# A change to a kernel

A Trainium2 kernel in raw Bass. Each change is traced through the code before it is run; then its result is given, and at the end why.

## The kernel

This version passes the check below. Parts that the changes do not touch are left out, as marked.

~~~python
from contextlib import ExitStack
import numpy as np
import concourse.bass as bass
from concourse import mybir
F32 = mybir.dt.float32
F32R = mybir.dt.float32r
BF16 = mybir.dt.bfloat16
I32 = mybir.dt.int32
U32 = mybir.dt.uint32
U16 = mybir.dt.uint16
ALU = mybir.AluOpType
ACT = mybir.ActivationFunctionType
AX = mybir.AxisListType
P = 128
# ... lines 15 to 22 left out
def done(n):
    return n + (1 + LEAD)
def freed(n, depth):
    return n + (1 + LEAD - depth)
def build_layer(nc, x, src, dst, Wq, bq, Wv, bv, Wg, bg, gamma, beta, out):
    N, D = x.shape
    E = src.shape[0]
    B = D // P
    TILES = -(-N // P)
    FULL = N // P
# ... lines 33 to 39 stand in the diff
    BATCH = 6
    AHEAD = 12
    COLS = GROUPS * P
    LN_EPS = 1e-5
    NORM_EPS = 1e-10
    QV_STEPS, COS_STEPS, SIN_STEPS, OUT_STEPS = 3, 4, 6, 4
    QV_LOOPS, COS_LOOPS, SIN_LOOPS = FULL // 3, FULL // 4, FULL // 6
    OUT_LOOPS = FULL // 4
    COS_SEQ = QV_LOOPS + 1
# ... lines 49 to 55 stand in the diff
    turned_x = nc.dram_tensor("turned_x", [TILES * P, 2 * D], F32).ap()
    ctx = ExitStack()
    with ctx:
        def sb(name, shape, dt):
            return ctx.enter_context(nc.sbuf_tensor(name, shape, dt))
        def sem(name):
            return ctx.enter_context(nc.semaphore(name))
        def bank(name):
            return ctx.enter_context(nc.psum_tensor(name, [P, D], F32))
        nodes = sb("nodes", [P, TILES * D], F32)
        weights = sb("weights", [P, 4, B, D], F32R)
        split = sb("split", [P, 8, D], F32R)
        rows = sb("rows", [P, 4, D], F32R)
        operands = sb("operands", [P, 8, D], F32R)
        stage = sb("stage", [P, 6, D], F32)
        own_rows = sb("own_rows", [P, D], F32)
        combine = sb("combine", [P, D], F32)
        bias = sb("bias", [P, 2, D], F32)
# ... lines 74 to 81 left out
        ident = sb("ident", [P, P], F32)
# ... lines 83 to 86 left out
        dinv = sb("dinv", [P, TILES], F32)
# ... lines 88 to 92 left out
        sums = sb("sums", [P, B, 4], F32R)
# ... lines 94 to 99 left out
        banks = [bank(f"bank{n}") for n in range(8)]
        gcn_banks = banks[0:2]
        edge_banks = banks[6], banks[7], banks[0], banks[4]
        sum_rows = stage[0:4, 2, :]
        turned_banks = banks[2], banks[7]
        ln_eps = small[:, 15:16]
        part = lambda n, w=COLS: nodes[:, n * COLS:n * COLS + w]
        dst_nat = part(0).bitcast(I32)
        src_nat = part(1).bitcast(I32)
        src_f = part(2)
# ... lines 110 to 120 stand in the diff
        col = misc[:, 80:88]
# ... lines 122 to 138 stand in the diff
        g_hi, g_lo = split[:, 0:4, :], split[:, 4:8, :]
        hi_ring = [split[:, n, :] for n in range(SPLIT)]
        row_ring = [split[:, SPLIT + n, :] if n < 5 else rows[:, n - 5, :] for n in range(RING)]
        def plain(ap):
            return ap.bitcast(F32)
        def tile_of(ap, t, w=D):
# ... lines 145 to 150 stand in the diff
        for name in (
# ... lines 152 to 158 stand in the diff
            "q_kept", "angle_ready", "cos_sin_ready", "m_summed", "m_hi", "moment_ready",
            "moment_hi", "sums_kept", "sums_turned", "cs_rounded", "o_products", "o_hi", "o_norm_ready", "o_stats1", "o_squared1", "o_squared2",
            "o_final", "o_scaled2", "dve_chain", "edges_f", "ident_ready", "raw_split",
            "edges_turned", "edges_kept", "limits_ready", "limits_turned", "ranges_ready",
            "ranges_turned", "schedule_ready", "dst_staged", "bins_used", "bins_ready", "g_x_split",
            "degrees_summed", "dinv_ready", "chunk_hot", "chunk_split",
            "extra_split", "gcn_summed", "v_summed", "spread_step", "extremes_turned",
            "factor_spread", "cs_split", "o_split", "o_normed", "o_root1", "o_stats2",
            "o_root2", "variance_linked", "factors_linked", "norm_linked", "mix_linked",
            "affine_linked", "o_factors_linked", "g_raw_loaded", "q_raw_loaded", "v_raw_loaded",
# ... lines 169 to 175 stand in the diff
        mv_loaded = [sem(f"mv_loaded{n}") for n in range(2)]
        ox_loaded = [sem(f"ox_loaded{n}") for n in range(2)]
        oc_loaded = [sem(f"oc_loaded{n}") for n in range(4)]
        o_stored = [sem(f"o_stored{n}") for n in range(4)]
        block = ctx.enter_context(nc.Block())
        def wait_apart(eng, semaphore, value):
            value = eng.to_reg(value) if not isinstance(value, int) else value
            eng.wait_ge(s["setup_done"], 1)
# ... lines 184 to 202 left out
        def _(sp):
            sp.wait_ge(s["pads_set"], 1)
            for ap, nat, arrived in ((dst, dst_nat, s["dst_loaded"]), (src, src_nat, s["src_loaded"])):
# ... lines 206 to 209 left out
                             ap[0:whole * P].rearrange("(g p e) -> p g e", p=P, e=P)).then_inc(arrived, 16)
                sp.dma_start(view[0:left, GROUPS - 1, :],
# ... lines 212 to 225 stand in the diff
            sp.dma_start(bias[:, 0, :], row(bq)).then_inc(s["bias_loaded"], 16)
            sp.dma_start(bias[:, 1, :], row(bv)).then_inc(s["bias_loaded"], 16)
            sp.dma_start(bias_raw, row(bg)).then_inc(s["bias_loaded"], 16)
            def xt_view(t):
                return dram_rows(turned_x, t, P).rearrange("p (l d) -> p l d", d=D)
            def xt_store(t):
# ... lines 232 to 253 stand in the diff
                sp.dma_start(own_rows[:, :], dram_rows(table, seq, P)).then_inc(s["own_loaded"], 16)
            def combine_load(seq):
                sp.wait_ge(s["combined_stored"], seq * 16)
                sp.dma_start(combine[:, :], dram_rows(values, seq, P)).then_inc(s["combine_loaded"], 16)
# ... lines 258 to 296 left out
            def out_loads(i, j, r):
# ... lines 298 to 300 left out
                sp.dma_start(stage[:, 2 + j, :], dram_rows(combined, n, P)).then_inc(oc_loaded[j], 16)
                sp.wait_ge(s["o_stats2"], freed(n, 2))
                sp.dma_start(stage[0:r, j % 2, :], dram_rows(x, n, r)).then_inc(ox_loaded[j % 2], 16)
# ... lines 304 to 311 left out
            out_loads(OUT_LOOPS, 0, TAIL)
            sp.wait_ge(o_stored[0], 16 * (OUT_LOOPS + 1))
            for j in range(1, OUT_STEPS):
                sp.wait_ge(o_stored[j], 16 * OUT_LOOPS)
        @block.gpsimd
# ... lines 317 to 330 stand in the diff
            pool.iota(first_node[:, :], pattern=[[P, TILES]], base=0, channel_multiplier=0,
                      allow_small_or_imprecise_dtypes=True)
            pool.memset(zero_bf[:, :], 0.0).then_inc(s["consts_set"], 1)
            pool.sem_inc(s["chunk_indexed"], LEAD)
            pool.sem_inc(s["extra_indexed"], LEAD)
            pool.wait_ge(s["setup_done"], 1)
            pool.wait_ge(s["table_written"], 16 * TILES)
            extras_done = pool.alloc_register("pool_extras")
            pool.reg_mov(extras_done, 0)
            def gather_tile(seq):
# ... lines 341 to 343 left out
                if seq >= 2:
                    pool.wait_ge(s["chunk_hot"], done(chunk_number(seq - 2, PER_TILE - 1)))
                pool.tensor_copy(dst_slots[:, at:at + PER_TILE], dst_cols[:, bass.ds(first, PER_TILE)])\
                    .then_inc(s["dst_staged"], 1)
                for k in range(PER_TILE):
                    if k % BATCH == 0:
                        wait_apart(pool, s["chunk_rounded"], freed(chunk_number(seq, k + BATCH - 1), PER_TILE))
# ... lines 351 to 374 left out
        def _(act):
            for name in ("g_x_hi", "g_kept", "chunk_rounded", "q_rect", "q_root",
                         "q_kept", "m_hi", "o_hi", "o_root1", "o_root2", "o_scaled2"):
                act.sem_inc(s[name], LEAD)
            extras_done = act.alloc_register("act_extras")
            act.reg_mov(extras_done, 0)
            def round_weight(n, name, hi):
                act.wait_ge(s[name], 16)
                act.copy(hi, raws[n]).then_inc(s["raw_rounded"], 1)
            round_weight(0, "g_raw_loaded", g_hi)
            def g_step(t, n, r):
                turned = banks[1 + n][:, :].rearrange("p (b c) -> p b c", c=P)[:, :, 0:r]
                x_hi = operands[:, t % 4, :].rearrange("p (b c) -> p b c", c=P)[:, :, 0:r]
                act.wait_ge(s["g_x_turned"], done(t))
                act.wait_ge(s["g_summed"], freed(t, 4))
                act.wait_ge(xt_stored[t % 4], t // 4 * 16)
# ... lines 391 to 417 stand in the diff
                act.wait_ge(s["chunk_summed"], freed(n, SPLIT))
                act.copy(hi_ring[k % SPLIT], plain(row_ring[k % RING])).then_inc(s["chunk_rounded"], 1)
            def extra_chunks(seq, surplus):
                with act.If(surplus > 0):
                    first, end = surplus_range(act, seq)
                    with act.Fori(first + PER_TILE, end):
# ... lines 424 to 426 left out
                        act.copy(extra_hi[:, :], plain(extra_row[:, :])).then_inc(s["extra_rounded"], 1)
                        act.reg_add(extras_done, extras_done, 1)
            def store_combined(seq):
                if exists(seq):
                    act.wait_ge(s["gcn_combined"], done(seq))
                    act.dma_start(dram_rows(combined, seq, P), combine[:, :]).then_inc(s["combined_stored"], 16)
            def v_store(t, j):
                act.wait_ge(s["v_kept"], done(t))
                act.dma_start(dram_rows(values, t, P), stage[:, 3 + j, :]).then_inc(v_stored[j], 16)
# ... lines 436 to 545 left out
        def _(dve):
# ... lines 547 to 572 left out
            for n, ap in enumerate((dst_cols, src_cols)):
                dve.wait_ge(s["edges_turned"], 2 * n + 1)
                dve.tensor_copy(ap[:, 0:B * P], edge_banks[2 * n][:, :]).then_inc(s["edges_kept"], 1)
                dve.wait_ge(s["edges_turned"], 2 * n + 2)
                dve.tensor_copy(ap[:, B * P:COLS], edge_banks[2 * n + 1][:, 0:COLS - B * P]).then_inc(s["edges_kept"], 1)
# ... lines 578 to 585 left out
            dve.memset(row_sum[:, :], 0.0).then_inc(s["columns_ready"], 1)
            dve.wait_ge(s["raw_rounded"], 1)
            dve.tensor_tensor(g_lo, raws[0], plain(g_hi), ALU.subtract).then_inc(s["raw_split"], 1)
            nat = dst_f.rearrange("p (g e) -> p g e", e=P)
            wide = [P, TILES, GROUPS]
            across = lambda ap: ap.unsqueeze(1).to_broadcast(wide)
# ... lines 592 to 654 stand in the diff
                x_lo = operands[:, 4 + t % 4, :].rearrange("p (b c) -> p b c", c=P)[:, :, 0:r]
                dve.wait_ge(s["g_x_hi"], done(t))
                dve.tensor_tensor(x_lo, turned, plain(x_hi), ALU.subtract).then_inc(s["g_x_split"], 1)
# ... lines 658 to 681 stand in the diff
                    dve.wait_ge(s["dst_staged"], seq + 1)
                dve.wait_ge(s["chunk_summed"], freed(n, SPLIT))
                dve.tensor_scalar(one_hot[:, k % SPLIT, :], node_id[:, :], float(seq * P),
                                  column(dst_slots, seq % 2 * PER_TILE + k), ALU.add, ALU.is_equal)\
# ... lines 686 to 689 left out
            def add_own(seq):
                dve.wait_ge(s["combine_loaded"], seq * 16 + 16)
                dve.wait_ge(s["own_loaded"], seq * 16 + 16)
                dve.scalar_tensor_tensor(combine[:, :], own_rows[:, :], column(dinv, seq), combine[:, :],
                                         ALU.mult, ALU.add).then_inc(s["own_added"], 1)
# ... lines 695 to 832 left out
            def o_split(n, slot):
# ... lines 834 to 908 left out
        def _(pe):
            for name in ("g_x_turned", "g_summed", "bins_used", "chunk_summed", "gcn_summed",
                         "v_summed", "q_summed", "m_summed", "o_turned", "o_normed", "o_products"):
                pe.sem_inc(s[name], LEAD)
            pe.sem_inc(s["extra_summed"], LEAD)
            extras_done = pe.alloc_register("pe_extras")
            pe.reg_mov(extras_done, 0)
            def products(out_ap, pairs, start, stop):
                for n, ((a_hi, a_lo), (b_hi, b_lo)) in enumerate(pairs):
                    pe.matmul(out_ap, a_hi, b_hi, start=start and n == 0, stop=False, skip_group_check=True)
                    pe.matmul(out_ap, a_hi, b_lo, start=False, stop=False, skip_group_check=True)
                    last = pe.matmul(out_ap, a_lo, b_hi, start=False, stop=stop and n == len(pairs) - 1,
                                     skip_group_check=True)
                return last
            pe.wait_ge(s["consts_set"], 3)
            pe.wait_ge(s["edges_f"], 2)
            for n, source in enumerate((dst_f, src_f)):
                for g in range(GROUPS):
                    last = pe.transpose(edge_banks[2 * n + g // B][:, g % B * P:(g % B + 1) * P],
                                        source[:, g * P:(g + 1) * P], ident[:, :])
                    if g in (B - 1, GROUPS - 1):
# ... lines 930 to 941 stand in the diff
                              start=True, stop=True)
                    pe.matmul(banks[7][0:1, 2 * TILES:3 * TILES], col[0:TILES, 3:4], ident[0:TILES, 0:TILES],
                              start=True, stop=True).then_inc(s["ranges_turned"], 1)
            def turn(bank_, x_in, r):
# ... lines 946 to 959 stand in the diff
                pairs = [((operands[:, t % 4, b * P:b * P + r], operands[:, 4 + t % 4, b * P:b * P + r]),
                          (g_hi[:, b, :], g_lo[:, b, :])) for b in blocks]
                return products(banks[3 + n][0:r, :], pairs, blocks[0] == 0, blocks[-1] == B - 1)
# ... lines 963 to 985 stand in the diff
                    pe.wait_ge(s["gcn_combined"], freed(seq, 2))
                pe.wait_ge(s["chunk_split"], done(chunk_number(seq, k)))
                pe.matmul(gcn_banks[seq % 2][:, :], one_hot[:, slot, :], hi_ring[slot], start=k == 0, stop=False,
                          skip_group_check=True)
                pe.matmul(gcn_banks[seq % 2][:, :], one_hot[:, slot, :], row_ring[k % RING], start=False, stop=False,
                          skip_group_check=True).then_inc(s["chunk_summed"], 1)
            def end_tile(seq, surplus):
                with pe.If(surplus > 0):
                    first, end = surplus_range(pe, seq)
                    with pe.Fori(first + PER_TILE, end):
                        had = pe.snap(extras_done)
                        pe.wait_ge(s["extra_split"], had + 1)
                        pe.matmul(gcn_banks[seq % 2][:, :], extra_hot[:, :], extra_hi[:, :], start=False, stop=False,
                                  skip_group_check=True)
                        pe.matmul(gcn_banks[seq % 2][:, :], extra_hot[:, :], extra_row[:, :], start=False, stop=False,
                                  skip_group_check=True).then_inc(s["extra_summed"], 1)
                        pe.reg_add(extras_done, extras_done, 1)
# ... lines 1003 to 1009 stand in the diff
                if at == 0:
                    pe.wait_ge(x_loaded[j], t // QV_STEPS * 16 + 16)
                    pe.wait_ge(s["v_kept"], freed(t, QV_STEPS))
                    pe.wait_ge(s["q_biased"], freed(t, QV_STEPS))
# ... lines 1014 to 1021 left out
                    x_product(banks[5 + j], j, [3], 0).then_inc(s["q_summed"], 1)
# ... lines 1023 to 1028 stand in the diff
                    for j in range(steps):
                        if i > 0:
                            qv_step(i * QV_STEPS + j, j, k - 6 * j)
                    if k == AHEAD:
                        surplus = surplus_of(pe, i)
# ... lines 1034 to 1041 stand in the diff
            pe.wait_ge(s["spread_step"], 1)
            pe.matmul(banks[3][0:1, 0:P], small[:, 0:1], ident[:, :], start=True, stop=True)
            pe.matmul(banks[3][0:1, P:2 * P], small[:, 1:2], ident[:, :], start=True, stop=True)\
# ... lines 1045 to 1048 left out
            def m_products(sweep, slot, t, r, blocks):
                f = operands[0:r, 4 * slot, :], operands[0:r, 4 * slot + 1, :]
                v = operands[0:r, 4 * slot + 2, :], operands[0:r, 4 * slot + 3, :]
                for b in blocks:
                    f_b = f[0][:, b * P:(b + 1) * P], f[1][:, b * P:(b + 1) * P]
                    if sweep == 0 and b == 0:
                        pe.matmul(banks[7][0:4, :], cs[0:r, t, :], f[0], start=False, stop=False,
                                  skip_group_check=True)
                    if sweep == 0 and b == 1:
                        pe.matmul(banks[7][0:2, :], cs[0:r, t, 0:2], f[1], start=False, stop=False,
                                  skip_group_check=True)
                    last = products(banks[3 + b][:, :], [(f_b, v)], False, False)
                return last
            def m_rounds(sweep, loops, steps, seq0, span):
# ... lines 1063 to 1066 left out
                for i in range(0, loops):
                    for k in range(PER_TILE):
                        for j in range(steps):
# ... lines 1070 to 1072 left out
                            if 0 <= at < span:
                                blocks = [at] if span == 4 else ([0, 1], [2], [3])[at]
                                last = m_products(sweep, (j + sweep) % 2, i * steps + j, P, blocks)
# ... lines 1076 to 1081 left out
                pe.wait_ge(s["m_split"], done(FULL + sweep * TILES))
                m_products(sweep, sweep, FULL, TAIL, range(B)).then_inc(s["m_summed"], 1)
            pe.wait_ge(s["v_kept"], done(FULL))
            pe.wait_ge(s["q_biased"], done(FULL))
# ... lines 1086 to 1090 left out
            for b in range(B):
                last = pe.matmul(banks[2][:, 2 * b:2 * b + 2], sum_rows[:, b * P:(b + 1) * P], both_parts[:, :],
                                 start=True, stop=True)
            last.then_inc(s["sums_turned"], 1)
            pe.wait_ge(s["moment_ready"], 4)
            m_rounds(1, SIN_LOOPS, SIN_STEPS, SIN_SEQ, 3)
            def o_turn(n, slot):
                pe.wait_ge(s["o_split"], freed(n, 2))
                pe.wait_ge(s["o_norm_ready"], freed(n, 2))
                turn(turned_banks[slot], tile_of(nodes, n), P).then_inc(s["o_turned"], 1)
# ... lines 1101 to 1114 stand in the diff
                return products(banks[3 + 2 * slot + which][:, :], pairs, blocks[0] == 0, blocks[-1] == B - 1)
            def out_round(i, steps):
                for k in range(PER_TILE if steps > 1 else 4):
                    for j in range(steps):
                        n, at, slot = i * OUT_STEPS + j, k - 4 * j, j % 2
                        if at == 0:
                            if steps > 1:
# ... lines 1122 to 1131 stand in the diff
                            o_product(1, slot, [2, 3]).then_inc(s["o_products"], 1)
                    if steps > 1 and k == AHEAD:
# ... lines 1134 to 1138 left out
            pe.wait_ge(s["moment_split"], 8)
# ... lines 1140 to 1158 left out
~~~

## The check

Each version is built for the chip and then run in the instruction-level simulator with its race detector on. The run must end, and the outputs must be finite and agree with the reference within bounds. A version can fail by a data race, a semaphore race, a deadlock, NaN or inf, wrong values, a read of memory that it has not written, or a refusal by the build. The simulator fills memory that was never written with NaN and refuses most reads of bytes that still belong to an earlier tile.

## Change 1, to the kernel above

~~~diff
--- before.py
+++ after.py
@@ -33,7 +33,11 @@
     TAIL = N - FULL * P
     CHUNKS = -(-E // P)
     GROUPS = -(-CHUNKS // P)
-    HIST = -(-CHUNKS // TILES)
+    HIST = 18
+    HALF = (10, 8)
+    UNITS = -(-CHUNKS // HIST)
+    HIST_TILES = -(-UNITS // 2)
+    SCALED = HIST_TILES + 4
     PER_TILE = 18
     RING = 9
     SPLIT = 3
@@ -49,7 +53,7 @@
     SIN_SEQ = COS_SEQ + COS_LOOPS
     OUT_SEQ = SIN_SEQ + SIN_LOOPS
     assert B == 4 and TAIL and FULL == 48 and OUT_SEQ + OUT_LOOPS == TILES
-    assert HIST * TILES <= COLS and CHUNKS + PER_TILE <= COLS and PER_TILE % RING == 0 == PER_TILE % BATCH
+    assert HIST * UNITS <= COLS and CHUNKS + PER_TILE <= COLS and PER_TILE % RING == 0 == PER_TILE % BATCH
     table = nc.dram_tensor("scaled_g", [TILES * P, D], F32).ap()
     values = nc.dram_tensor("values", [TILES * P, D], F32).ap()
     combined = nc.dram_tensor("gcn_plus_values", [TILES * P, D], F32).ap()
@@ -110,11 +114,13 @@
         dst_i = part(3).bitcast(I32)
         mod_i = part(4).bitcast(I32)
         div_i = part(5).bitcast(I32)
-        late = 25 * D
+        bias_raw = nodes[:, 12 * D:13 * D]
+        counter = nodes[:, 26 * D:26 * D + HALF[0] * 64].bitcast(BF16).rearrange("p (j c) -> p j c", c=HALF[0])
+        degrees = nodes[:, 31 * D:31 * D + P]
+        late = 44 * D
         dst_f = nodes[:, late:late + COLS]
         neg = nodes[:, late + COLS:late + 2 * COLS]
-        misc = nodes[:, late + 2 * COLS:late + 3 * COLS]
-        bias_raw = nodes[:, late + 3 * COLS:late + 3 * COLS + D]
+        misc = nodes[:, late + 2 * COLS:late + 2 * COLS + 600]
         chunk_id = misc[:, 0:GROUPS]
         limit = misc[:, 8:8 + TILES]
         ext = misc[:, 64:64 + 2 * GROUPS]
@@ -122,17 +128,15 @@
         lim_lo = misc[:, 96:96 + TILES]
         lim_hi = misc[:, 160:160 + TILES]
         grid = misc[:, 256:256 + TILES * GROUPS].rearrange("p (t g) -> p t g", g=GROUPS)
-        dst_mod = nodes[:, 47 * D:47 * D + COLS]
+        dst_mod = combine[:, :].bitcast(BF16)[:, 0:COLS]
         dst_div = own_rows[:, :].bitcast(BF16)[:, 0:COLS]
-        HALF = (-(-HIST // 2), HIST // 2)
         mod_hot = [stage[:, 2:6, :].rearrange("p a d -> p (a d)")[:, h * HALF[0] * 64:(h + 1) * HALF[0] * 64]
-                   .bitcast(BF16).rearrange("p (c j) -> p c j", j=P) for h in range(2)]
+                   .bitcast(BF16).rearrange("p (j c) -> p j c", c=HALF[0]) for h in range(2)]
         DIVW = TILES + 1
         div_base = 2 * HALF[0] * 64
         div_hot = [stage[:, 2:6, :].rearrange("p a d -> p (a d)")
                    [:, div_base + h * HALF[0] * DIVW // 2:div_base + (h + 1) * HALF[0] * DIVW // 2]
-                   .bitcast(BF16).rearrange("p (c j) -> p c j", j=DIVW) for h in range(2)]
-        iota_bf = sb("iota_bf", [P, P], BF16)
+                   .bitcast(BF16).rearrange("p (j c) -> p j c", c=HALF[0]) for h in range(2)]
         zero_bf = sb("zero_bf", [P, P], BF16)
         raws = [nodes[:, (32 + n * B) * D:(32 + (n + 1) * B) * D].rearrange("p (k n) -> p k n", n=D)
                 for n in range(3)]
@@ -145,6 +149,13 @@
             return ap[:, t * w:(t + 1) * w] if isinstance(t, int) else ap[:, bass.ds(t * w, w)]
         def dram_rows(ap, t, r):
             return ap[t * P:t * P + r, :] if isinstance(t, int) else ap[bass.ds(t * P, r), :]
+        def rows_of(t):
+            return TAIL if t == FULL else P
+        WIDE = 28
+        def x_slot(t):
+            return t % 2 if t < WIDE else t % 4
+        def x_loads_until(t):
+            return sum(x_slot(u) == x_slot(t) for u in range(t + 1))
         def column(ap, c):
             return ap[:, c:c + 1] if isinstance(c, int) else ap[:, bass.ds(c, 1)]
         s = {}
@@ -152,7 +163,7 @@
             "setup_done", "pads_set", "dst_loaded", "src_loaded", "bias_loaded", "g_x_turned",
             "g_scaled", "table_written", "own_added", "own_loaded", "combined_stored",
             "combine_loaded", "m_split", "v_kept", "q_biased", "rows_bias_loaded",
-            "moment_split", "o_turned", "consts_set", "columns_ready", "chunk_indexed", "extra_indexed",
+            "moment_split", "o_turned", "consts_set", "columns_ready", "bias_summed", "degrees_flat", "degrees_turned", "chunk_indexed", "extra_indexed",
             "chunk_rounded", "chunk_summed", "extra_landed", "extra_summed", "raw_rounded",
             "g_summed", "g_x_hi", "g_kept", "degrees_kept", "root_taken", "extra_rounded",
             "gcn_combined", "q_summed", "q_rect", "q_stats", "q_root", "q_scaled",
@@ -169,7 +180,7 @@
         ):
             s[name] = sem(name)
         landed = [sem(f"row_landed{n}") for n in range(RING)]
-        g_x_loaded = [sem(f"g_x_loaded{n}") for n in range(2)]
+        g_x_loaded = [sem(f"g_x_loaded{n}") for n in range(4)]
         x_loaded = [sem(f"x_loaded{n}") for n in range(3)]
         xt_stored = [sem(f"xt_stored{n}") for n in range(4)]
         v_stored = [sem(f"v_stored{n}") for n in range(3)]
@@ -212,14 +223,18 @@
                              ap[whole * P:(whole + left) * P].rearrange("(p e) -> p e", e=P)).then_inc(arrived, 16)
                 sp.dma_start(view[left:left + 1, GROUPS - 1, 0:E - E // P * P],
                              ap[E // P * P:E].rearrange("(p e) -> p e", p=1)).then_inc(arrived, 16)
-            def g_load(n, t, r):
-                sp.wait_ge(s["g_x_turned"], freed(t, 2))
+            def g_load(t):
+                r, n = rows_of(t), x_slot(t)
+                if t in (WIDE + 2, WIDE + 3):
+                    sp.wait_ge(s["degrees_summed"], 1)
+                else:
+                    sp.wait_ge(s["g_x_turned"], freed(t, 2 if t < WIDE else 4))
                 sp.dma_start(stage[0:r, n, :], dram_rows(x, t, r)).then_inc(g_x_loaded[n], 16)
             def raw_load(raw, weight, arrived):
                 sp.dma_start(raw, weight.rearrange("(k p) n -> p k n", p=P)).then_inc(s[arrived], 16)
             raw_load(raws[0], Wg, "g_raw_loaded")
-            g_load(0, 0, P)
-            g_load(1, 1, P)
+            g_load(0)
+            g_load(1)
             raw_load(raws[1], Wq, "q_raw_loaded")
             raw_load(raws[2], Wv, "v_raw_loaded")
             row = lambda v: v.rearrange("(a n) -> a n", a=1).to_broadcast([P, D])
@@ -232,22 +247,42 @@
                 sp.wait_ge(s["g_x_split"], done(t))
                 both = plain(operands[:, :, :]).rearrange("p (l n) d -> p l n d", l=2)[:, :, t % 4, :]
                 sp.dma_start(xt_view(t), both).then_inc(xt_stored[t % 4], 16)
-            for t in range(0, TILES):
-                if t + 2 < TILES:
-                    g_load(t % 2, t + 2, TAIL if t + 2 == FULL else P)
-                xt_store(t)
+            def table_store(t):
+                if t < SCALED:
+                    sp.wait_ge(s["g_scaled"], t + 1)
+                else:
+                    sp.wait_ge(s["g_kept"], done(t))
+                sp.dma_start(dram_rows(table, t, P), tile_of(nodes, t)).then_inc(s["table_written"], 16)
             def x_load(t, j):
                 sp.wait_ge(s["q_summed"], freed(t, QV_STEPS))
-                both = plain(operands[:, 0:6, :]).rearrange("p (l n) d -> p l n d", l=2)[:, :, j, :]
+                both = plain(operands[:, :, :]).rearrange("p (l n) d -> p l n d", l=2)[:, :, 1 + j, :]
                 sp.dma_start(both, xt_view(t)).then_inc(x_loaded[j], 16)
-            sp.wait_ge(s["g_summed"], done(FULL))
+            def first_x_load(j):
+                last = FULL - QV_STEPS + j
+                sp.wait_ge(s["g_summed"], done(last))
+                sp.wait_ge(xt_stored[last % 4], 16 * (last // 4 + 1))
+                sp.wait_ge(xt_stored[j % 4], 16)
+                x_load(j, j)
+            for t in range(0, TILES):
+                if t <= WIDE:
+                    g_load(t + 2)
+                if t == WIDE:
+                    g_load(t + 3)
+                if t >= WIDE and t + 4 < TILES:
+                    g_load(t + 4)
+                xt_store(t)
+                if 0 <= t - SCALED < SCALED // 2:
+                    table_store(2 * (t - SCALED))
+                    table_store(2 * (t - SCALED) + 1)
+                if t - 2 >= SCALED:
+                    table_store(t - 2)
+            first_x_load(0)
+            first_x_load(1)
+            table_store(FULL - 1)
+            first_x_load(2)
+            table_store(FULL)
             for n in range(4):
                 sp.wait_ge(xt_stored[n], 16 * len(range(n, TILES, 4)))
-            for j in range(QV_STEPS):
-                x_load(j, j)
-            for t in range(0, TILES):
-                sp.wait_ge(s["g_scaled"], t + 1)
-                sp.dma_start(dram_rows(table, t, P), tile_of(nodes, t)).then_inc(s["table_written"], 16)
             sp.wait_ge(s["table_written"], 16 * TILES)
             def own_load(seq):
                 sp.wait_ge(s["own_added"], freed(seq, 1))
@@ -317,14 +352,14 @@
         def _(pool):
             pool.memset(dst_nat, -1)
             pool.memset(src_nat, 0).then_inc(s["pads_set"], 1)
-            pool.memset(nodes[:, 47 * D + COLS:], 0.0)
+            pool.memset(nodes[:, FULL * D:], 0.0)
             pool.memset(ident[:, :], 0.0).then_inc(s["consts_set"], 1)
             pool.wait_ge(s["consts_set"], 1)
             pool.affine_select(out=ident[:, :], in_=ident[:, :], compare_op=ALU.not_equal, fill=1.0, base=0,
                                pattern=[[-1, P]], channel_multiplier=1).then_inc(s["consts_set"], 1)
             pool.iota(node_id[:, :], pattern=[[1, P]], base=0, channel_multiplier=0,
                       allow_small_or_imprecise_dtypes=True)
-            pool.iota(iota_bf[:, :], pattern=[[1, P]], base=0, channel_multiplier=0,
+            pool.iota(counter, pattern=[[1, P], [0, HALF[0]]], base=0, channel_multiplier=0,
                       allow_small_or_imprecise_dtypes=True)
             pool.iota(chunk_id, pattern=[[P, GROUPS]], base=0, channel_multiplier=1,
                       allow_small_or_imprecise_dtypes=True)
@@ -391,27 +426,35 @@
                 act.copy(x_hi, turned).then_inc(s["g_x_hi"], 1)
             def g_keep(t, n, r):
                 act.wait_ge(s["g_summed"], done(t))
-                act.copy(tile_of(nodes, t)[0:r, :], banks[3 + n][0:r, :]).then_inc(s["g_kept"], 1)
+                if t < SCALED:
+                    act.copy(tile_of(nodes, t)[0:r, :], banks[3 + n][0:r, :]).then_inc(s["g_kept"], 1)
+                else:
+                    act.activation(tile_of(nodes, t)[0:r, :], banks[3 + n][0:r, :], ACT.Copy, scale=dinv[0:r, t:t + 1])                        .then_inc(s["g_kept"], 1)
             g_step(0, 0, P)
             g_step(1, 1, P)
             for t in range(0, TILES):
                 if t + 2 < TILES:
-                    g_step(t + 2, t % 2, TAIL if t + 2 == FULL else P)
+                    g_step(t + 2, t % 2, rows_of(t + 2))
                 if t == 2:
                     round_weight(1, "q_raw_loaded", weights[:, 0, :, :])
                 if t == 4:
                     round_weight(2, "v_raw_loaded", weights[:, 2, :, :])
                 if t == 0:
                     act.wait_ge(s["columns_ready"], 1)
-                if t == 25:
-                    act.wait_ge(s["setup_done"], 1)
-                if t == 32:
+                if t == 12:
+                    act.wait_ge(s["bias_summed"], 1)
+                if t == HIST_TILES + 2:
+                    act.wait_ge(s["degrees_kept"], 1)
+                    act.activation(dinv[:, :], dinv[:, :], ACT.Sqrt).then_inc(s["root_taken"], 1)
+                if t == SCALED:
+                    act.wait_ge(s["dinv_ready"], 1)
+                if t == 36:
                     act.wait_ge(s["raw_split"], 1 + 2 * B)
-                if t == FULL:
-                    act.wait_ge(s["bins_ready"], done(2 * FULL + 1))
-                g_keep(t, t % 2, TAIL if t == FULL else P)
-            act.wait_ge(s["degrees_kept"], 1)
-            act.activation(dinv[:, :], dinv[:, :], ACT.Sqrt).then_inc(s["root_taken"], 1)
+                if t == 44:
+                    act.wait_ge(s["limits_ready"], 1)
+                if t == 47:
+                    act.wait_ge(s["ranges_turned"], 1)
+                g_keep(t, t % 2, rows_of(t))
             def chunk(seq, k):
                 n = chunk_number(seq, k)
                 act.wait_ge(landed[k % RING], seq * (16 * PER_TILE // RING) + 16 * (k // RING + 1))
@@ -592,63 +635,77 @@
             down = lambda ap: ap.unsqueeze(2).to_broadcast(wide)
             def between_tiles(t):
                 if t == 1:
+                    dve.wait_ge(s["bias_loaded"], 48)
+                    dve.tensor_tensor(bias[:, 1, :], bias[:, 1, :], bias_raw, ALU.add).then_inc(s["bias_summed"], 1)
+                if 3 <= t < 3 + 4 * B and t % 2:
+                    n, b = 1 + (t - 3) // (2 * B), (t - 3) // 2 % B
+                    dve.wait_ge(s["raw_rounded"], n + 1)
+                    dve.tensor_tensor(weights[:, 2 * n - 1, b, :], raws[n][:, b, :], plain(weights[:, 2 * n - 2, b, :]),
+                                      ALU.subtract).then_inc(s["raw_split"], 1)
+                if t == HIST_TILES:
+                    dve.wait_ge(s["degrees_summed"], 1)
+                    dve.tensor_copy(degrees[0:TILES, :], banks[5][0:TILES, 0:P]).then_inc(s["degrees_flat"], 1)
+                if t == HIST_TILES + 1:
+                    dve.wait_ge(s["degrees_turned"], 1)
+                    dve.tensor_scalar(dinv[:, :], banks[6][:, 0:TILES], 1.0, 1e-12, ALU.add, ALU.max)                        .then_inc(s["degrees_kept"], 1)
+                if t == HIST_TILES + 2:
+                    dve.wait_ge(s["root_taken"], 1)
+                    dve.reciprocal(dinv[:, :], dinv[:, :]).then_inc(s["dinv_ready"], 1)
+                    dve.wait_ge(s["dinv_ready"], 1)
+                if 0 <= t - (SCALED - 1) < SCALED // 2:
+                    for n in (2 * (t - SCALED + 1), 2 * (t - SCALED + 1) + 1):
+                        g = tile_of(nodes, n)
+                        dve.wait_ge(s["g_kept"], done(n))
+                        dve.tensor_scalar(g, g, column(dinv, n), None, ALU.mult).then_inc(s["g_scaled"], 1)
+                if t == 27:
                     link(dve.tensor_scalar(neg, dst_f, 0.0, 65536.0, ALU.is_lt, ALU.mult))
-                if t == 2:
+                if t == 28:
                     link(dve.tensor_tensor(neg, neg, dst_f, ALU.add))
-                if t == 3:
+                if t == 29:
                     link(dve.tensor_reduce(ext[:, 0:GROUPS], neg.rearrange("p (g e) -> p g e", e=P), AX.X, ALU.min))
-                if t == 4:
+                if t == 30:
                     link(dve.tensor_reduce(ext[:, GROUPS:], nat, AX.X, ALU.max))
-                if t == 5:
+                if t == 31:
                     link(dve.tensor_tensor(grid, across(ext[:, GROUPS:]), down(first_node[:, :]), ALU.is_ge))
-                if t == 6:
+                if t == 32:
                     link(dve.tensor_scalar(small[:, 0:GROUPS], chunk_id, BIG, None, ALU.subtract))
                     link(dve.tensor_tensor(grid, grid, across(small[:, 0:GROUPS]), ALU.mult))
-                if t == 7:
+                if t == 33:
                     link(dve.tensor_reduce(lim_lo, grid, AX.X, ALU.min))
                     link(dve.tensor_scalar(limit, first_node[:, :], float(P), None, ALU.add))
-                if t == 8:
+                if t == 34:
                     link(dve.tensor_tensor(grid, across(ext[:, 0:GROUPS]), down(limit), ALU.is_lt))
                     link(dve.tensor_scalar(small[:, 0:GROUPS], chunk_id, 1.0, None, ALU.add))
-                if t == 9:
+                if t == 35:
                     link(dve.tensor_tensor(grid, grid, across(small[:, 0:GROUPS]), ALU.mult))
-                if t == 10:
+                if t == 36:
                     dve.tensor_reduce(lim_hi, grid, AX.X, ALU.max).then_inc(s["limits_ready"], 1)
-                if t == 12:
+                if t == 39:
                     dve.wait_ge(s["limits_turned"], 1)
                     link(dve.tensor_reduce(col[0:TILES, 0:1], banks[6][0:TILES, 0:P], AX.X, ALU.min))
                     link(dve.tensor_reduce(col[0:TILES, 1:2], banks[6][0:TILES, P:2 * P], AX.X, ALU.max))
-                if t == 13:
+                if t == 40:
                     link(dve.tensor_scalar(col[0:TILES, 0:1], col[0:TILES, 0:1], BIG, float(CHUNKS - 1), ALU.add, ALU.min))
                     link(dve.tensor_scalar(col[0:TILES, 2:3], col[0:TILES, 0:1], float(PER_TILE), None, ALU.add))
-                if t == 14:
+                if t == 41:
                     link(dve.tensor_tensor(col[0:TILES, 1:2], col[0:TILES, 1:2], col[0:TILES, 2:3], ALU.max))
-                    dve.tensor_tensor(col[0:TILES, 3:4], col[0:TILES, 1:2], col[0:TILES, 2:3], ALU.subtract)\
-                        .then_inc(s["ranges_ready"], 1)
-                if t == 16:
+                    dve.tensor_tensor(col[0:TILES, 3:4], col[0:TILES, 1:2], col[0:TILES, 2:3], ALU.subtract)                        .then_inc(s["ranges_ready"], 1)
+                if t == 44:
                     dve.wait_ge(s["ranges_turned"], 1)
                     dve.tensor_copy(schedule[:, :], banks[7][0:1, 0:3 * TILES]).then_inc(s["schedule_ready"], 1)
-                if t == 17:
+                if t == 45:
                     dve.wait_ge(s["schedule_ready"], 1)
-                    dve.wait_ge(s["bias_loaded"], 48)
-                    dve.tensor_tensor(bias[:, 1, :], bias[:, 1, :], bias_raw, ALU.add).then_inc(s["setup_done"], 1)
-                if 18 <= t < 18 + 2 * B:
-                    n, b = 1 + (t - 18) // B, (t - 18) % B
-                    dve.wait_ge(s["raw_rounded"], n + 1)
-                    dve.tensor_tensor(weights[:, 2 * n - 1, b, :], raws[n][:, b, :], plain(weights[:, 2 * n - 2, b, :]),
-                                      ALU.subtract).then_inc(s["raw_split"], 1)
+                    dve.sem_inc(s["setup_done"], 1)
             def bins(t, half):
                 c0 = t * HIST + half * HALF[0]
                 count = HALF[half]
                 cols = lambda ap: (ap[:, c0:c0 + count] if isinstance(t, int) else ap[:, bass.ds(c0, count)])
                 dve.wait_ge(s["bins_used"], freed(t * 2 + half, 2))
-                dve.tensor_tensor(div_hot[half][:, 0:count, 0:TILES],
-                                  iota_bf[:, 0:TILES].unsqueeze(1).to_broadcast([P, count, TILES]),
-                                  cols(dst_div).unsqueeze(2).to_broadcast([P, count, TILES]), ALU.is_equal)
-                for c in range(count):
-                    last = dve.tensor_scalar(mod_hot[half][:, c, :], iota_bf[:, :], column(dst_mod, c0 + c), None,
-                                             ALU.is_equal)
-                last.then_inc(s["bins_ready"], 1)
+                dve.tensor_tensor(div_hot[half][:, 0:TILES, 0:count], counter[:, 0:TILES, 0:count],
+                                  cols(dst_div).unsqueeze(1).to_broadcast([P, TILES, count]), ALU.is_equal)
+                dve.tensor_tensor(mod_hot[half][:, :, 0:count], counter[:, :, 0:count],
+                                  cols(dst_mod).unsqueeze(1).to_broadcast([P, P, count]), ALU.is_equal)\
+                    .then_inc(s["bins_ready"], 1)
             def g_split(t, n, r):
                 turned = banks[1 + n][:, :].rearrange("p (b c) -> p b c", c=P)[:, :, 0:r]
                 x_hi = operands[:, t % 4, :].rearrange("p (b c) -> p b c", c=P)[:, :, 0:r]
@@ -658,24 +715,16 @@
             g_split(0, 0, P)
             g_split(1, 1, P)
             for t in range(0, TILES):
-                bins(t, 0)
+                if t < HIST_TILES:
+                    bins(2 * t, 0)
                 if t + 2 < TILES:
-                    g_split(t + 2, t % 2, TAIL if t + 2 == FULL else P)
-                bins(t, 1)
+                    g_split(t + 2, t % 2, rows_of(t + 2))
+                if t < HIST_TILES:
+                    bins(2 * t, 1)
+                if t < HIST_TILES and 2 * t + 1 < UNITS:
+                    bins(2 * t + 1, 0)
+                    bins(2 * t + 1, 1)
                 between_tiles(t)
-            dve.wait_ge(s["degrees_summed"], 1)
-            dve.tensor_scalar(dinv[:, :], banks[5][:, 0:TILES], 1.0, 1e-12, ALU.add, ALU.max)\
-                .then_inc(s["degrees_kept"], 1)
-            dve.wait_ge(s["root_taken"], 1)
-            dve.reciprocal(dinv[:, :], dinv[:, :]).then_inc(s["dinv_ready"], 1)
-            dve.wait_ge(s["dinv_ready"], 1)
-            dve.wait_ge(s["g_kept"], done(FULL))
-            for i in range(0, FULL // 4):
-                for n in range(4):
-                    g = tile_of(nodes, i * 4 + n)
-                    dve.tensor_scalar(g, g, column(dinv, i * 4 + n), None, ALU.mult).then_inc(s["g_scaled"], 1)
-            g = tile_of(nodes, FULL)
-            dve.tensor_scalar(g, g, dinv[:, FULL:FULL + 1], None, ALU.mult).then_inc(s["g_scaled"], 1)
             def chunk(seq, k):
                 n = chunk_number(seq, k)
                 if k == 0:
@@ -930,12 +979,15 @@
                         last.then_inc(s["edges_turned"], 1)
             pe.wait_ge(s["ident_ready"], 3)
             def between_tiles(t):
-                if t == 12:
+                if t == HIST_TILES + 1:
+                    pe.wait_ge(s["degrees_flat"], 1)
+                    pe.transpose(banks[6][:, 0:TILES], degrees[0:TILES, :], ident[0:TILES, 0:TILES])                        .then_inc(s["degrees_turned"], 1)
+                if t == 37:
                     pe.wait_ge(s["limits_ready"], 1)
                     pe.matmul(banks[6][0:TILES, 0:P], lim_lo, ident[:, :], start=True, stop=True)
                     pe.matmul(banks[6][0:TILES, P:2 * P], lim_hi, ident[:, :], start=True, stop=True)\
                         .then_inc(s["limits_turned"], 1)
-                if t == 16:
+                if t == 42:
                     pe.wait_ge(s["ranges_ready"], 1)
                     pe.matmul(banks[7][0:1, 0:TILES], col[0:TILES, 0:1], ident[0:TILES, 0:TILES], start=True, stop=True)
                     pe.matmul(banks[7][0:1, TILES:2 * TILES], col[0:TILES, 1:2], ident[0:TILES, 0:TILES],
@@ -946,14 +998,15 @@
                 for b in range(B):
                     last = pe.transpose(bank_[:, b * P:b * P + r], x_in[0:r, b * P:(b + 1) * P], ident[0:r, 0:r])
                 return last
-            def g_turn(t, i, n, r):
-                pe.wait_ge(g_x_loaded[n], i * 16 + 16)
+            def g_turn(t):
+                n, r = t % 2, rows_of(t)
+                pe.wait_ge(g_x_loaded[x_slot(t)], 16 * x_loads_until(t))
                 pe.wait_ge(s["g_x_split"], freed(t, 2))
-                turn(banks[1 + n], stage[:, n, :], r).then_inc(s["g_x_turned"], 1)
+                turn(banks[1 + n], stage[:, x_slot(t), :], r).then_inc(s["g_x_turned"], 1)
             def bins(t, half):
                 pe.wait_ge(s["bins_ready"], done(t * 2 + half))
                 for c in range(HALF[half]):
-                    last = pe.matmul(banks[5][:, 0:TILES], mod_hot[half][:, c, :], div_hot[half][:, c, 0:TILES],
+                    last = pe.matmul(banks[5][0:TILES, 0:P], div_hot[half][:, 0:TILES, c], mod_hot[half][:, :, c],
                                      start=False, stop=False, skip_group_check=True)
                 last.then_inc(s["bins_used"], 1)
             def g_product(t, n, r, blocks):
@@ -963,23 +1016,28 @@
             def g_tile(t, n, r):
                 pe.wait_ge(s["g_x_split"], done(t))
                 if t + 2 < TILES:
-                    g_turn(t + 2, (t + 2) // 2, n, TAIL if t + 2 == FULL else P)
+                    g_turn(t + 2)
                 pe.wait_ge(s["g_kept"], freed(t, 2))
                 g_product(t, n, r, [0, 1])
-                bins(t, 0)
+                if t < HIST_TILES:
+                    bins(2 * t, 0)
+                    bins(2 * t, 1)
                 g_product(t, n, r, [2, 3]).then_inc(s["g_summed"], 1)
-                bins(t, 1)
+                if t < HIST_TILES and 2 * t + 1 < UNITS:
+                    bins(2 * t + 1, 0)
+                    bins(2 * t + 1, 1)
+                if t == HIST_TILES - 1:
+                    pe.matmul(banks[5][0:TILES, 0:P], zero_bf[:, 0:TILES], zero_bf[:, :], start=False, stop=True,
+                              skip_group_check=True).then_inc(s["degrees_summed"], 1)
                 between_tiles(t)
-            g_turn(0, 0, 0, P)
-            g_turn(1, 0, 1, P)
+            g_turn(0)
+            g_turn(1)
             pe.wait_ge(s["raw_split"], 1)
             pe.wait_ge(s["edges_kept"], 4)
-            pe.matmul(banks[5][:, 0:TILES], zero_bf[:, :], zero_bf[:, 0:TILES], start=True, stop=False,
+            pe.matmul(banks[5][0:TILES, 0:P], zero_bf[:, 0:TILES], zero_bf[:, :], start=True, stop=False,
                       skip_group_check=True)
             for t in range(0, TILES):
-                g_tile(t, t % 2, TAIL if t == FULL else P)
-            pe.matmul(banks[5][:, 0:TILES], zero_bf[:, :], zero_bf[:, 0:TILES], start=False, stop=True,
-                      skip_group_check=True).then_inc(s["degrees_summed"], 1)
+                g_tile(t, t % 2, rows_of(t))
             def chunk(seq, k):
                 slot = k % SPLIT
                 if k == 0:
@@ -1003,7 +1061,7 @@
                 pe.matmul(gcn_banks[seq % 2][:, 0:8], ident_r[:, :], zeros_r[:, 0:8], start=False, stop=True,
                           skip_group_check=True).then_inc(s["gcn_summed"], 1)
             def x_product(bank_, j, blocks, which):
-                pairs = [((operands[:, j, b * P:(b + 1) * P], operands[:, 3 + j, b * P:(b + 1) * P]),
+                pairs = [((operands[:, 1 + j, b * P:(b + 1) * P], operands[:, 5 + j, b * P:(b + 1) * P]),
                           (weights[:, which, b, :], weights[:, which + 1, b, :])) for b in blocks]
                 return products(bank_[:, :], pairs, blocks[0] == 0, blocks[-1] == B - 1)
             def qv_step(t, j, at):
@@ -1023,6 +1081,10 @@
             def qv_round(i, steps):
                 if i == 0:
                     for j in range(steps):
+                        if j == 1:
+                            pe.wait_ge(s["g_kept"], done(FULL))
+                        if j == 2:
+                            pe.wait_ge(s["setup_done"], 1)
                         for at in range(5):
                             qv_step(j, j, at)
                 for k in range(PER_TILE):
@@ -1034,8 +1096,6 @@
                     chunk(i, k)
                 end_tile(i, surplus)
             pe.wait_ge(s["raw_split"], 1 + 2 * B)
-            pe.wait_ge(s["g_kept"], done(FULL))
-            pe.wait_ge(s["degrees_kept"], 1)
             for i in range(0, QV_LOOPS):
                 qv_round(i, QV_STEPS)
             qv_round(QV_LOOPS, 1)
@@ -1101,14 +1161,12 @@
             def o_pairs(slot, blocks):
                 hi, lo = operands[:, 2 * slot, :], operands[:, 2 * slot + 1, :]
                 return [(hi[:, b * P:(b + 1) * P], lo[:, b * P:(b + 1) * P]) for b in blocks]
-            def o_norms(n, slot):
-                pe.wait_ge(s["o_split"], done(n))
+            def o_norms(n, slot, b):
                 both = turned_banks[slot]
-                for b, (hi, lo) in enumerate(o_pairs(slot, range(B))):
-                    pe.matmul(both[:, 0:4], hi, sums[:, b, :], start=b == 0, stop=False, skip_group_check=True)
-                    last = pe.matmul(both[:, 0:2], lo, sums[:, b, 0:2], start=False, stop=b == B - 1,
-                                     skip_group_check=True)
-                last.then_inc(s["o_normed"], 1)
+                (hi, lo), = o_pairs(slot, [b])
+                pe.matmul(both[:, 0:4], hi, sums[:, b, :], start=b == 0, stop=False, skip_group_check=True)
+                return pe.matmul(both[:, 0:2], lo, sums[:, b, 0:2], start=False, stop=b == B - 1,
+                                 skip_group_check=True)
             def o_product(which, slot, blocks):
                 pairs = [(f, (weights[:, 2 * which, b, :], weights[:, 2 * which + 1, b, :]))
                          for b, f in zip(blocks, o_pairs(slot, blocks))]
@@ -1122,10 +1180,14 @@
                                 o_turn(n + 1, (j + 1) % 2)
                             pe.wait_ge(s["o_split"], done(n))
                             pe.wait_ge(s["o_stats1"], freed(n, 2))
-                            o_norms(n, slot)
-                            o_product(0, slot, [0, 1])
+                            for b in (0, 1):
+                                o_product(0, slot, [b])
+                                o_norms(n, slot, b)
                         if at == 1:
-                            o_product(0, slot, [2, 3])
+                            for b in (2, 3):
+                                o_product(0, slot, [b])
+                                last = o_norms(n, slot, b)
+                            last.then_inc(s["o_normed"], 1)
                         if at == 2:
                             o_product(1, slot, [0, 1])
                         if at == 3:
~~~

### Trace

1. The diff in order.
- HIST is fixed at 18 and HALF at (10, 8); UNITS, HIST_TILES and SCALED are new, and the assert uses UNITS.
- bias_raw, dst_f, neg and misc move inside `nodes`, where counter and degrees are new; dst_mod moves to `combine`; mod_hot and div_hot swap axes; iota_bf goes.
- New helpers: rows_of, WIDE = 28, x_slot and x_loads_until.
- Semaphores bias_summed, degrees_flat and degrees_turned are added; g_x_loaded grows to four.
- SP: g_load has new slots and waits; table_store is interleaved; x_load uses operand slots 1+j and 5+j; first_x_load is new.
- Pool: memset range and iota target change.
- Act: new waits; tiles from SCALED on are scaled during evacuation.
- DVE: degree work moves forward and limit work moves to t = 27..45; bins becomes two tensor_tensor ops.
- PE: degrees accumulate as [TILES, P] in bank 5 and are transposed into bank 6; waits move; o_norms is split per block.

2. Numbers. FULL = 48, TILES = 49, B = 4, D = 512. E is not printed. The grid needs 256 + 49*GROUPS columns of misc's 600, and GROUPS = 7 gives 599, an almost exact fit. The table loop stores tiles 0..2*(SCALED//2)-1 and then tiles from SCALED on, so SCALED must be even. GROUPS = 7 means CHUNKS of at least 769, hence UNITS at least 43, HIST_TILES at least 22 and SCALED at least 26. Counter at 26*D must survive until the histogram ends, which would fit SCALED = 26, with `if t == SCALED:` then waiting for dinv_ready before tile 26 is written. Working values, the smallest that fit, as E is not printed: COLS = 896, HIST_TILES = 22, SCALED = 26.

3. Do the moved buffers collide in `nodes`? Parts 0..5 end at 5376, below 12*D = 6144 (bias_raw). Counter holds 13312..13952, in tiles 26 and 27. Degrees sits in tile 31, raws in tiles 32..43. dst_f is 22528..23424, neg runs to 24320, misc to 24920. Act waits bias_summed before tile 12, degrees_kept before tile HIST_TILES + 2, dinv_ready before tile SCALED, raw_split 9 before 36, limits_ready before 44 and ranges_turned before 47. Tiles 32..35 hold raws[0], whose last printed reader is g_lo, and PE waits raw_split 1 before any product. The grid overlaps the first columns of tile 48; its last read is the t = 36 reduce, behind limits_ready. No collision.

4. Are the one-hot sizes right? mod_hot takes 640 words per half and div_hot 250, so 2*640 + 2*250 = 1780 of 2048 words in stage slots 2..5. The iota fills counter as [P, 128, 10], and bins reads `counter[:, :, 0:count]` with count 10 or 8. `combine` gives 1024 bf16 columns for 896, and residues up to 127 are exact in bf16. The op that writes dst_mod is left out.

5. PSUM degrees. The zeroing matmul and the histogram matmuls write the same `banks[5][0:TILES, 0:P]`; stationary is div_hot (49 columns), moving is mod_hot (128). The copy waits degrees_summed, the transpose waits degrees_flat, and dinv waits degrees_turned. The limits reuse bank 6 at PE t = 37 after limits_ready, which DVE raises long after reading that bank. This chain holds.

6. Now the x loads. `x_slot(t)` is t % 2 below 28 and t % 4 from 28. The wait is `freed(t, 2 if t < WIDE else 4)`, where freed(n, d) equals done(n-d).
- t = 2: slot 0, waits done(0). Previous occupant 0. Good.
- t = 27: slot 1, waits done(25). Previous occupant 25. Good.
- t = 28: slot 28 % 4 = 0, waits done(24). The previous occupant of slot 0 is tile 26, as x_slot(26) = 0.
- t = 29: slot 1, waits done(25). The previous occupant is tile 27.
- t = 30, 31: slots 2 and 3, wait degrees_summed, which covers the one-hots there.
- t = 32: slot 0, waits done(28). Good.
So the depth of 4 is wrong on its face for 28 and 29. The question is whether something else on SP orders them.

7. SP before g_load(28). It is issued in loop trip 26 by `if t <= WIDE: g_load(t + 2)`. Trip 25 ends with xt_store(25), which waits `g_x_split` done(25). The table condition `0 <= t - SCALED` is false at trip 25. Thus SP knows only that tile 25 has been split.

8. Does split(25) imply that tile 26 was turned? PE turns tile 25 in g_tile(23) and tile 26 in g_tile(24). g_tile(24) first waits g_x_split done(24), then g_turn(26) waits g_x_loaded[0] and reads stage slot 0. DVE splits tile 25 in its trip 23 after g_x_hi(25); Act reaches g_step(25) after g_keep(22). None of these follows turn(26). PE still has the products of tile 23 between turn(25) and turn(26), so split(25) can readily come first.

9. So load 28 writes stage slot 0 with no edge after PE's transposes of tile 26 there. Nor does an edge show load 26 has landed: the only consumer wait is in g_turn(26). The Trainium skill's DMA page says that two DMAs on one engine or queue are not ordered and that completion is known only by the semaphore, so loads 26 and 28 are also unordered writes. Both raise g_x_loaded[0], so PE's wait for 16*14 could be met partly by load 28; that is a semaphore hazard from the same cause.

10. Is load 29 covered? If SCALED = 26, SP trip 26 ends with table_store(0) and table_store(1), waiting g_scaled 2. DVE would raise that in between_tiles(25), after g_split(27) in trip 25, which follows turn(27). With SCALED = 26, load 29 would be ordered by that path. Had SCALED been 24, the same path would have covered load 28; with 26 the first table_store comes one statement too late.

11. Remaining places. first_x_load(j) waits g_summed of tiles 45..47 and their stores before reusing operand slots 1..3 and 5..7; tile 48 keeps slots 0 and 4. table_written reaches 16*49, since with SCALED = 26 the first 26 tiles go in pairs during trips 26..38, tiles 26..46 through t - 2, and 47 and 48 at the end. DVE waits limits_turned at t = 39 against PE t = 37, and ranges_turned at 44 against PE t = 42; PE's two-tile lookahead needs nothing later from DVE, so no cycle appears. In o_norms, start falls at b == 0 and stop at b == 3 in the turned bank, while the interleaved products use other banks.

12. Weighing. The unordered reuse of stage slot 0 by load 28 stands if SCALED = 26, which the buffer sizes allow. The data conflict arises when load 28 writes, before its increments land, so a data race is forecast ahead of the semaphore race and of wrong values. The remaining doubt is the unprinted E.

Verdict before the run: it fails with a data race (chance of passing: 12 in 100).

### Result

The version failed with a data race.

~~~text
RaceCondition: Single-core race (core 0)
WRITE(stage) without proper synchronization with prior op WRITE(stage) that updates g_x_loaded0 to 224, but this WRITE only waited on g_x_loaded0 >= 208. Both are SDMA packets (numbered per (queue, engine) ring, over the whole run, in the order their producers registered them): prior is packets on HWDGE queue of SP (qSPDynamicHW) engines 0,1,2,3,4,5,6,7,8,9,10,11,12,13,14,15 (#62 on engine 0); current is packets on HWDGE queue of SP (qSPDynamicHW) engines 0,1,2,3,4,5,6,7,8,9,10,11,12,13,14,15 (#66 on engine 0): same ring (engine 0), but no packet from #62 up to (not including) #66 carries DMB  [cut]
Prior Instruction I-166 :  SP DMACopy wait:S[g_x_turned]>=43 out=[dt.float32@stage_set:[[3072, 128], [1, 512]]] in=[dt.float32@in_x_set+1703936:[[512, 128], [1, 512]]] queue=qSPDynamicHW mode=Copy oob_is_err=True cce_op=AluOpType.bypass single_packet=False ant_dge_precooked=True  update:S[g_x_loaded0]+=16
Current Instruction I-174 :  SP DMACopy wait:S[g_x_turned]>=43 out=[dt.float32@stage_set:[[3072, 128], [1, 512]]] in=[dt.float32@in_x_set+1835008:[[512, 128], [1, 512]]] queue=qSPDynamicHW mode=Copy oob_is_err=True cce_op=AluOpType.bypass single_packet=False ant_dge_precooked=True  update:S[g_x_loaded0]+=16
~~~

## Trying a fix

Steps 6 to 9 found this. Prior I-166 is load 26, current I-174 load 28: both wait for g_x_turned 43, too early for load 26's count of 224. Slots alternate through load 29, so depth 2 must extend to loads 28 and 29.

~~~diff
--- before.py
+++ after.py
@@ -229,5 +229,5 @@
                     sp.wait_ge(s["degrees_summed"], 1)
                 else:
-                    sp.wait_ge(s["g_x_turned"], freed(t, 2 if t < WIDE else 4))
+                    sp.wait_ge(s["g_x_turned"], freed(t, 2 if t < WIDE + 2 else 4))
                 sp.dma_start(stage[0:r, n, :], dram_rows(x, t, r)).then_inc(g_x_loaded[n], 16)
             def raw_load(raw, weight, arrived):
~~~

Load 28 now waits for turn 26, which itself waited for the full 224 of g_x_loaded0, so both the landing and the read come first. Load 29 likewise waits for turn 27. PE makes these turns in g_tile(24) and g_tile(25), which need neither new load, so no cycle is expected. Slots and counts stay unchanged. A second fault hidden in the later, partly unprinted phases remains the main risk. Chance of passing: 83 in 100.

The patched version passed the check.

The pass confirms the deeper wait: load 28 now follows turn 26, which needed the full count, so the fault is cured; this was run in the simulator, not on a chip. With SCALED = 26 it gives up only issuing load 28 before turn 26. For load 29, "depth 2 must extend to loads 28 and 29" depends on SCALED: by step 10, if SCALED = 26, `table_store(1)` would already have ordered load 29; no run tested its longer wait alone.

## Why change 1 failed

Within one DMA ring a write after an earlier write is not ordered, and nothing is ordered across engines. The Trainium skill's DMA page makes the completion semaphore the only proof of landing; a wait on the reader serves because that reader waited for it.

Before the change, two slots and `freed(t, 2)` agreed at every tile. On a chip, rows of two tiles could mix, or tile 26 be overwritten before PE transposes it (not run).

The trace in hindsight. Steps 6 to 9 decided it. The message reports the write-write pair; the conflict with PE's read comes from the same wait.

One false phrase, step 10: "one statement too late". With SCALED = 26, after `g_load(28)` comes `xt_store(26)`, and only then `table_store(0)`.

Step 2 inferred SCALED = 26 because E is unprinted; with 24, the wait of `table_store(3)` in trip 25 would have ordered load 28, so the failure speaks against 24. It does not exclude 28, which the printed asserts also allow; load 29 would then have lacked an order after turn 27 as well. Step 9's shared-count hazard on `g_x_loaded[0]` is gone in the patched version, since load 28 follows turn 26. Step 4 left the writer of dst_mod unseen.

To carry over. When a buffer ring changes depth partway, check the first tile in each slot after the switch against the slot's actual previous occupant, and make its wait, or an earlier wait on the issuing engine, prove that occupant both landed and was read.
